# A change to a kernel

A Trainium2 kernel in Tile for eight cores. Each change is traced through the code before it is run; then its result is given, and at the end why.

## The inputs

From the reference program:

~~~python
kernel_name = 'mk_flamingo_gated_d1_seqx_r4_bbd7c3'
~~~

The reference program's inputs, by name, type and shape, before any split over the cores:

~~~text
x: bfloat16 [8, 256, 256]
ctx_1024: bfloat16 [8, 120, 256]
g_xattn: bfloat16 [1]
g_ffn: bfloat16 [1]
L0_xattn_Wq: bfloat16 [256, 256]
L0_xattn_bq: bfloat16 [256]
L0_xattn_Wk: bfloat16 [256, 256]
L0_xattn_bk: bfloat16 [256]
L0_xattn_Wv: bfloat16 [256, 256]
L0_xattn_bv: bfloat16 [256]
L0_ffn_router_w: bfloat16 [8, 256]
L0_ffn_gate_w: bfloat16 [8, 704, 256]
L0_ffn_up_w: bfloat16 [8, 704, 256]
L0_ffn_down_w: bfloat16 [8, 256, 704]
~~~

## The kernel

This version passes the check below.

~~~python
import concourse.bass as bass
import concourse.tile as tile
from concourse import mybir
from concourse.libnrt import PhysicalAddress, get_dma_mask_from_physical, logical_to_physical_core_id
BF = mybir.dt.bfloat16
F16 = mybir.dt.float16
F32 = mybir.dt.float32
ALU = mybir.AluOpType
ACT = mybir.ActivationFunctionType
AX = mybir.AxisListType
G = [list(range(8))]
CORES = ("core_a", "core_b", "hbm")
H, KV, I, E = 256, 120, 704, 8
A = 16
CAP = 2 * A
NS = E * CAP
SPINS1, SPINS2, SPINS3, SPINS4 = 1, 1, 4, 0
BIG = 4096.0
def input_shard_spec():
    return {
        "x": (CORES, None, None),
        "ctx_1024": (CORES, None, None),
        "L0_ffn_gate_w": (CORES, None, None),
        "L0_ffn_up_w": (CORES, None, None),
        "L0_ffn_down_w": (CORES, None, None),
    }
def kernel(tc: tile.TileContext, ins: dict, outs: list) -> None:
    nc = tc.nc
    pe, act, dve, pool, sp = nc.tensor, nc.scalar, nc.vector, nc.gpsimd, nc.sync
    out = outs[0]
    ET = mybir.EngineType
    order = {ET.PE, ET.Activation, ET.DVE, ET.Pool, ET.SP}
    with (
        tc.sbuf_pool(name="sb", bufs=1) as sb,
        tc.psum_pool(name="ps", bufs=1) as ps,
        tc.manual_schedule(engines=order),
    ):
        def st(shape, dt, name):
            return sb.tile(shape, dt, name=name)
        def pf(name):
            return ps.tile([128, 512], F32, name=name, tag="mm", bufs=6)
        def pb(name):
            return ps.tile([128, 1024], BF, name=name, tag="mm", bufs=6)
        disp = [st([128, E, 2 * CAP], BF, "disp%d" % t) for t in range(2)]
        yret = st([128, 2, 2, H], BF, "yret")
        gath = st([128, 2, 8, H], BF, "gath")
        idb = st([128, 128], BF, "idb")
        idf = st([128, 128], F32, "idf")
        oneb = st([128, 128], BF, "oneb")
        warm = st([128, 512], BF, "warm")
        epsb = st([128, 1], F32, "epsb")
        pool.memset(idb[:], 0.0)
        pool.affine_select(out=idb[:], in_=idb[:], pattern=[[1, 128]], compare_op=ALU.not_equal, fill=1.0, base=0, channel_multiplier=-1)
        with (
            tc.collective(replica_groups=G, shared_outs=[disp[0][:], disp[1][:], yret[:], gath[:]], sems=9) as cc,
        ):
            xs = st([128, 2, H], BF, "xs")
            cx = st([KV, H], BF, "cx")
            wq = st([128, 2, H], BF, "wq")
            wk = st([128, 2, H], BF, "wk")
            wv = st([128, 2, H], BF, "wv")
            wg = st([128, 5, H], BF, "wg")
            wu = st([128, 5, H], BF, "wu")
            wt = st([128, H], BF, "wt")
            wd = st([128, 2, I], BF, "wd")
            cb = st([128, 2, 2], BF, "cb")
            bk = st([128, 2], BF, "bk")
            bv = st([1, H], BF, "bv")
            wr = st([E, H], BF, "wr")
            gg = st([128, 2], BF, "gg")
            two = lambda t: t.rearrange("(t p) f -> p t f", p=128)
            col = lambda t: t.rearrange("(t p) -> p t", p=128)
            sp.dma_start(out=xs[:], in_=two(ins["x"][0]))
            act.dma_start(out=cx[:], in_=ins["ctx_1024"][0])
            sp.dma_start(out=wk[:], in_=two(ins["L0_xattn_Wk"][:]))
            act.dma_start(out=wq[:], in_=two(ins["L0_xattn_Wq"][:]))
            act.preload_act_table_set("natural_log_exp_and_others")
            sp.dma_start(out=bk[:], in_=col(ins["L0_xattn_bk"][:]))
            sp.dma_start(out=bv[:], in_=ins["L0_xattn_bv"][:].unsqueeze(0))
            sp.dma_start(out=wr[:], in_=ins["L0_ffn_router_w"][:])
            sp.dma_start(out=wv[:], in_=two(ins["L0_xattn_Wv"][:]))
            sp.dma_start(out=gg[:, 0:1], in_=ins["g_xattn"][:].unsqueeze(0).to_broadcast([128, 1]))
            sp.dma_start(out=gg[:, 1:2], in_=ins["g_ffn"][:].unsqueeze(0).to_broadcast([128, 1]))
            sp.dma_start(out=wg[:], in_=ins["L0_ffn_gate_w"][0, 0:640, :].rearrange("(t p) f -> p t f", p=128))
            sp.dma_start(out=wu[:], in_=ins["L0_ffn_up_w"][0, 0:640, :].rearrange("(t p) f -> p t f", p=128))
            sp.dma_start(out=wt[0:64, :], in_=ins["L0_ffn_up_w"][0, 640:704, :])
            sp.dma_start(out=wt[64:128, :], in_=ins["L0_ffn_gate_w"][0, 640:704, :])
            sp.dma_start(out=wd[:], in_=two(ins["L0_ffn_down_w"][0]))
            dve.memset(warm[:], 0.0)
            dve.memset(oneb[:], 1.0)
            dve.memset(idf[:], 0.0)
            dve.memset(epsb[:], 1e-5)
            a = st([128, 2, 6, NS], BF, "a")
            dT = st([128, 6, H], BF, "dT")
            dve.memset(a[64:128, :, 5, :], 0.0)
            dve.memset(dT[64:128, 5, :], 0.0)
            wrT = st([128, 2, E + 1], BF, "wrT")
            dve.memset(wrT[:, :, E], 1.0)
            tri = st([128, 128], BF, "tri")
            base_row = st([1, E], BF, "base_row")
            ttab = st([128, NS], F16, "ttab")
            tg = st([128, 2], F32, "tg")
            pool.affine_select(out=idf[:], in_=idf[:], pattern=[[1, 128]], compare_op=ALU.not_equal, fill=1.0, base=0, channel_multiplier=-1)
            pool.dma_start(out=cb[:, :, 1], in_=col(ins["L0_xattn_bq"][:]))
            pool.affine_select(out=tri[:], in_=oneb[:], pattern=[[1, 128]], compare_op=ALU.is_ge, fill=0.0, base=0, channel_multiplier=-1)
            pool.affine_select(out=tri[:], in_=tri[:], pattern=[[1, 128]], compare_op=ALU.not_equal, fill=-BIG, base=0, channel_multiplier=-1)
            pool.tensor_scalar(tg[:], gg[:], 20.0, -20.0, ALU.min, ALU.max)
            pool.iota(base_row[:], pattern=[[256, E]], base=int(BIG), channel_multiplier=0, allow_small_or_imprecise_dtypes=True)
            pool.iota(ttab[:].rearrange("p (j e a) -> p j e a", j=2, e=E), pattern=[[A, 2], [256, E], [1, A]], base=0, channel_multiplier=0, allow_small_or_imprecise_dtypes=True)
            x1_p = [ps.tile([128, 512], F32, name="x1_p%d" % t, tag="x1", bufs=2) for t in range(2)]
            spin_p = pf("spin_p")
            def spin(n):
                pe.matmul(spin_p[:, 0:n], lhsT=warm[:, 0:128], rhs=warm[:, 0:n], start=True, stop=True, skip_group_check=True)
            for i in range(4):
                spin(512)
            s6 = st([128, 2, 6], F32, "s6")
            mv1 = st([128, 2, 2], F32, "mv1")
            msd = st([128, 2, 2], F32, "msd")
            lnv = st([128, 2], F32, "lnv")
            rr = st([128, 2], F32, "rr")
            cT = st([128, 2, 128], BF, "cT")
            xT = st([128, 2, 256], BF, "xT")
            for ht in range(2):
                xT_p = pb("xT_p")
                for t in range(2):
                    pe.transpose(xT_p[:, t * 128:(t + 1) * 128], xs[:, t, ht * 128:(ht + 1) * 128], idb[:])
                act.copy(xT[:, ht, :], xT_p[:, 0:256])
            for t in range(2):
                dve.bn_stats(out=s6[:, t, :], in_=xs[:, t, :])
            cT_p = pb("cT_p")
            for ht in range(2):
                pe.transpose(cT_p[:, ht * 128: ht * 128 + KV], cx[:, ht * 128:(ht + 1) * 128], idb[0:KV, 0:KV])
            dve.tensor_copy(cT[:, :, 0:KV], cT_p[:, 0:256].rearrange("p (a b) -> p a b", a=2)[:, :, 0:KV])
            for t in range(2):
                dve.bn_aggr(out=mv1[:, t, :], in_=s6[:, t, :])
            act.activation(lnv[:], mv1[:, :, 1], ACT.Ln, bias=epsb[:], scale=1.0)
            act.activation(msd[:, :, 1], lnv[:], ACT.Exp, scale=0.5)
            act.activation(rr[:], lnv[:], ACT.Exp, scale=-0.5)
            dve.tensor_scalar(msd[:, :, 0], mv1[:, :, 0], -1.0, None, ALU.mult)
            spin(256)
            KT_p = pf("KT_p")
            for dt in range(2):
                for ht in range(2):
                    pe.matmul(KT_p[:, dt * 128: dt * 128 + KV], lhsT=wk[:, ht, dt * 128:(dt + 1) * 128], rhs=cT[:, ht, 0:KV], start=(ht == 0), stop=(ht == 1))
            KT = st([128, 2, 128], BF, "KT")
            dve.tensor_tensor(out=KT[:, :, 0:KV], in0=KT_p[:, 0:256].rearrange("p (a b) -> p a b", a=2)[:, :, 0:KV],
                              in1=bk[:].unsqueeze(2).to_broadcast([128, 2, KV]), op=ALU.add)
            cs_p = pf("cs_p")
            for dt in range(2):
                for ht in range(2):
                    pe.matmul(cs_p[:, dt:dt + 1], lhsT=wq[:, ht, dt * 128:(dt + 1) * 128], rhs=oneb[:, 0:1], start=(ht == 0), stop=(ht == 1))
            dve.tensor_copy(cb[:, :, 0], cs_p[:, 0:2])
            QT = st([128, 2, 256], BF, "QT")
            for dt in range(2):
                QT_p = pf("QT_p")
                for ht in range(2):
                    pe.matmul(QT_p[:, 0:256], lhsT=wq[:, ht, dt * 128:(dt + 1) * 128], rhs=xT[:, ht, :], start=(ht == 0), stop=(ht == 1))
                (dve.tensor_copy if dt else act.copy)(QT[:, dt, :], QT_p[:, 0:256])
            ms_p = pf("ms_p")
            for t in range(2):
                pe.transpose(ms_p[0:2, t * 128:(t + 1) * 128], msd[:, t, :], idf[:])
            msr = st([2, 256], F32, "msr")
            act.copy(msr[:], ms_p[0:2, 0:256])
            tgb = st([128, 2], F32, "tgb")
            act.activation(tg[:], tg[:], ACT.Exp, scale=2.0)
            pool.tensor_scalar(tg[:], tg[:], 1.0, None, ALU.add)
            sc_p = pf("sc_p")
            for dt in range(2):
                pe.matmul(sc_p[0:2, 0:KV], lhsT=cb[:, dt, :], rhs=KT[:, dt, 0:KV], start=(dt == 0), stop=(dt == 1))
            scr = st([2, 128], F32, "scr")
            dve.tensor_copy(scr[:, 0:KV], sc_p[0:2, 0:KV])
            wr_p = pb("wr_p")
            for ht in range(2):
                pe.transpose(wr_p[:, ht * E:(ht + 1) * E], wr[:, ht * 128:(ht + 1) * 128], idb[0:E, 0:E])
            wrR = st([128, 2, E], BF, "wrR")
            dve.tensor_copy(wrR[:].rearrange("p a b -> p (a b)"), wr_p[:, 0:2 * E])
            S_p = [pf("S_p%d" % t) for t in range(2)]
            for t in range(2):
                for dt in range(2):
                    pe.matmul(S_p[t][:, 0:KV], lhsT=QT[:, dt, t * 128:(t + 1) * 128], rhs=KT[:, dt, 0:KV], start=(dt == 0), stop=False)
            VT_p = pf("VT_p")
            VT = st([128, 2, 128], BF, "VT")
            vto = [VT_p[:, dt * 128: dt * 128 + KV] for dt in range(2)]
            for dt in range(2):
                for ht in range(2):
                    pe.matmul(vto[dt], lhsT=wv[:, ht, dt * 128:(dt + 1) * 128], rhs=cT[:, ht, 0:KV], start=(dt == 0 and ht == 0), stop=False, skip_group_check=True)
            for dt in range(2):
                pe.matmul(vto[dt], lhsT=bv[0:1, dt * 128:(dt + 1) * 128], rhs=oneb[0:1, 0:KV], start=False, stop=True, skip_group_check=True)
            dve.tensor_copy(VT[:, :, 0:KV], VT_p[:, 0:256].rearrange("p (a b) -> p a b", a=2)[:, :, 0:KV])
            dve.reciprocal(tg[:], tg[:])
            pool.tensor_scalar(tgb[:], tg[:], -2.0, 1.0, ALU.mult, ALU.add)
            pool.tensor_scalar(tgb[:, 0:1], tgb[:, 0:1], 1.0 / 16.0, None, ALU.mult)
            for t in range(2):
                pe.matmul(S_p[t][:, 0:KV], lhsT=msr[:, t * 128:(t + 1) * 128], rhs=scr[:, 0:KV], start=False, stop=True)
            ws_p = pf("ws_p")
            for ht in range(2):
                pe.matmul(ws_p[:, 0:E], lhsT=oneb[:], rhs=wrR[:, ht, :], start=(ht == 0), stop=(ht == 1))
            V_p = pf("V_p")
            V = st([KV, H], BF, "V")
            for ht in range(2):
                pe.matmul(V_p[0:KV, 0:H], lhsT=cT[:, ht, 0:KV], rhs=wv[:, ht, :], start=(ht == 0), stop=False)
            pe.matmul(V_p[0:KV, 0:H], lhsT=oneb[0:1, 0:KV], rhs=bv[:], start=False, stop=True)
            for t in range(2):
                pe.matmul(x1_p[t][:, 0:H], lhsT=idb[:], rhs=xs[:, t, :], start=True, stop=False, skip_group_check=True)
            for i in range(SPINS1):
                spin(512)
            def w_transposes(w, kt):
                w_p = pb("w_p")
                for it in range(5):
                    pe.transpose(w_p[:, it * 128:(it + 1) * 128], w[:, it, kt * 128:(kt + 1) * 128], idb[:])
                return w_p
            mx = st([128, 2], F32, "mx")
            nm = st([128, 2], F32, "nm")
            Pu = st([128, 2, 128], BF, "Pu")
            sm = st([128, 2], F32, "sm")
            rs = st([128, 2], F32, "rs")
            Pn = st([128, 2, 128], BF, "Pn")
            for t in range(2):
                dve.tensor_reduce(out=mx[:, t:t + 1], in_=S_p[t][:, 0:KV], axis=AX.X, op=ALU.max, negate=True)
                dve.tensor_mul(nm[:, t:t + 1], mx[:, t:t + 1], rr[:, t:t + 1])
                act.activation(Pu[:, t, 0:KV], S_p[t][:, 0:KV], ACT.Exp, bias=nm[:, t:t + 1], scale=rr[:, t:t + 1], accum_out=sm[:, t:t + 1])
            dve.scalar_tensor_tensor(out=wrT[:, :, 0:E], in0=ws_p[:, 0:E].unsqueeze(1).to_broadcast([128, 2, E]), scalar=-1.0 / H,
                                     in1=wrR[:], op0=ALU.mult, op1=ALU.add)
            for t in range(2):
                dve.reciprocal(rs[:, t:t + 1], sm[:, t:t + 1])
                dve.tensor_scalar(Pn[:, t, 0:KV], Pu[:, t, 0:KV], rs[:, t:t + 1], tgb[:, 0:1], ALU.mult, ALU.mult)
            act.copy(V[:], V_p[0:KV, 0:H])
            VW_p = pf("VW_p")
            for dt in range(2):
                pe.matmul(VW_p[0:KV, 0:E + 1], lhsT=VT[:, dt, 0:KV], rhs=wrT[:, dt, :], start=(dt == 0), stop=(dt == 1))
            VW = st([KV, E + 1], BF, "VW")
            act.copy(VW[:], VW_p[0:KV, 0:E + 1])
            lc_p = pf("lc_p")
            lg3 = lc_p[:, 0:2 * E + 2].rearrange("p (t e) -> p t e", t=2)
            cd3 = lc_p[:, 2 * E + 2:4 * E + 2].rearrange("p (t e) -> p t e", t=2)
            first = True
            for t in range(2):
                for ht in range(2):
                    pe.matmul(lg3[:, t, :], lhsT=xT[:, ht, t * 128:(t + 1) * 128], rhs=wrT[:, ht, :], start=first, stop=False, skip_group_check=True)
                    first = False
                pe.matmul(cd3[:, t, :], lhsT=oneb[0:1, :], rhs=base_row[:], start=False, stop=False, skip_group_check=True)
            gT = st([128, 2, 640], BF, "gT")
            uT = st([128, 2, 640], BF, "uT")
            tT = st([128, 2, 128], BF, "tT")
            PT = st([KV, 2, 128], BF, "PT")
            for t in range(2):
                PT_p = pb("PT_p")
                pe.transpose(PT_p[0:KV, 0:128], Pn[:, t, 0:KV], idb[:])
                dve.tensor_copy(PT[:, t, :], PT_p[0:KV, 0:128])
            gp0 = w_transposes(wg, 0)
            act.copy(gT[:, 0, :], gp0[:, 0:640])
            for i in range(SPINS4):
                spin(512)
            for t in range(2):
                pe.matmul(lg3[:, t, :], lhsT=PT[:, t, :], rhs=VW[:], start=False, stop=True, skip_group_check=True)
            for t in range(2):
                pe.matmul(x1_p[t][:, 0:H], lhsT=PT[:, t, :], rhs=V[:], start=False, stop=False, skip_group_check=True)
            gp1 = w_transposes(wg, 1)
            for i in range(SPINS2):
                spin(512)
            nm2 = st([128, 3], F32, "nm2")
            sq = st([128, H], F32, "sq")
            s62 = st([128, 6], F32, "s62")
            mv2 = st([128, 2, 2], F32, "mv2")
            lnv2 = st([128, 2], F32, "lnv2")
            r2 = st([128, 2], F32, "r2")
            lmax = st([128, 2], F32, "lmax")
            oh = st([128, 2, E], BF, "oh")
            slot = st([128, 2], F32, "slot")
            x1c = st([128, 2, H], BF, "x1c")
            P = st([128, 2, NS], BF, "P")
            P01 = st([128, 2, NS], BF, "P01")
            dve.tensor_scalar(nm2[:, 0:2], lg3[:, :, E], -1.0 / H, None, ALU.mult)
            dve.tensor_scalar(nm2[:, 2:3], lg3[:, 1, E:E + 1], -1.0 / (16 * H), None, ALU.mult)
            dve.tensor_reduce(out=lmax[:], in_=lg3[:, :, 0:E], axis=AX.X, op=ALU.max)
            dve.bn_stats(out=s62[:], in_=x1_p[0][:, 0:H])
            dve.tensor_tensor(out=oh[:], in0=lg3[:, :, 0:E], in1=lmax[:].unsqueeze(2).to_broadcast([128, 2, E]), op=ALU.is_equal)
            dve.bn_aggr(out=mv2[:, 0, :], in_=s62[:])
            act.activation(sq[:], x1_p[1][:, 0:H], ACT.Square, scale=1.0 / 16, bias=nm2[:, 2:3], accum_out=mv2[:, 1, 1:2])
            act.activation(x1c[:, 0, :], x1_p[0][:, 0:H], ACT.Identity, bias=nm2[:, 0:1])
            act.activation(lnv2[:], mv2[:, :, 1], ACT.Ln, bias=epsb[:], scale=1.0)
            act.activation(r2[:], lnv2[:], ACT.Exp, scale=-0.5)
            for t in range(2):
                pe.matmul(cd3[:, t, :], lhsT=tri[:], rhs=oh[:, t, :], start=False, stop=True, skip_group_check=True)
            dve.tensor_reduce(out=slot[:], in_=cd3, axis=AX.X, op=ALU.min)
            dve.tensor_scalar(x1c[:, 1, :], x1_p[1][:, 0:H], nm2[:, 1:2], None, ALU.add)
            for t in range(2):
                dve.tensor_scalar(P[:, t, :], ttab[:], slot[:, t:t + 1], r2[:, t:t + 1], ALU.is_equal, ALU.mult)
            for i in range(SPINS3):
                spin(512)
            xsend = [st([128, E, 2, CAP], BF, "xsend%d" % t) for t in range(2)]
            inc = []
            for t in range(2):
                for ht in range(2):
                    xe_p = pf("xe_p")
                    pe.matmul(xe_p[:, 0:NS], lhsT=x1c[:, t, ht * 128:(ht + 1) * 128], rhs=P[:, t, :], start=True, stop=True)
                    src = xe_p[:, 0:NS].rearrange("p (j e a) -> p j e a", j=2, e=E)
                    dst = xsend[t][:, :, ht, :].rearrange("p e (j a) -> p j e a", j=2)
                    (dve.tensor_copy if ht else act.copy)(dst, src)
                inc.append(cc.remote_dma_broadcast_einops(
                    disp[t][:], xsend[t][:].rearrange("p e a c -> p e (a c)"), remote_sem=cc.sems[t], rearrange="R p S f -> S p R f"))
            for t in range(2):
                pool.tensor_scalar(P01[:, t, :], ttab[:], slot[:, t:t + 1], None, ALU.is_equal)
            act.preload_act_table_set("silu_and_others")
            dve.tensor_copy(gT[:, 1, :], gp1[:, 0:640])
            tp = pb("tp")
            for kt in range(2):
                pe.transpose(tp[:, kt * 128:(kt + 1) * 128], wt[:, kt * 128:(kt + 1) * 128], idb[:])
            dve.tensor_copy(tT[:].rearrange("p a b -> p (a b)"), tp[:, 0:256])
            for kt in range(2):
                up = w_transposes(wu, kt)
                dve.tensor_copy(uT[:, kt, :], up[:, 0:640])
            dp = []
            for half in range(2):
                w_p = pb("w_p")
                dp.append(w_p)
                for q in range(3):
                    it = half * 3 + q
                    n = 128 if it < 5 else 64
                    for ht in range(2):
                        pe.transpose(w_p[0:n, (q * 2 + ht) * 128:(q * 2 + ht + 1) * 128], wd[:, ht, it * 128: it * 128 + n], idb[:])
            ysend = st([128, 2, 2, H], BF, "ysend")
            PTr = st([128, 2, 2, 128], BF, "PTr")
            y_p = {}
            def up_stage(t, its):
                rhs = [disp[t][:].rearrange("p s (k j a) -> p k j s a", k=2, j=2)[:, kt] for kt in range(2)]
                for it in its:
                    g_p = pf("g_p")
                    sg = sb.tile([128, NS], F32, name="sg", tag="sg", bufs=3)
                    if it == 5:
                        for kt in range(2):
                            pe.matmul(g_p[:, 0:NS], lhsT=tT[:, kt, :], rhs=rhs[kt], start=(kt == 0), stop=(kt == 1))
                        act.activation(sg[0:64, :], g_p[64:128, 0:NS], ACT.Silu)
                        dve.tensor_mul(a[0:64, t, 5, :], sg[0:64, :], g_p[0:64, 0:NS])
                    else:
                        u_p = pf("u_p")
                        for (o, wT) in ((g_p, gT), (u_p, uT)):
                            for kt in range(2):
                                pe.matmul(o[:, 0:NS], lhsT=wT[:, kt, it * 128:(it + 1) * 128], rhs=rhs[kt], start=(kt == 0), stop=(kt == 1))
                        act.activation(sg[:], g_p[:, 0:NS], ACT.Silu)
                        dve.tensor_mul(a[:, t, it, :], sg[:], u_p[:, 0:NS])
            def down_stage(t, j, its):
                if its[0] == 5:
                    y_p[t, j] = pf("y_p")
                for it in its:
                    pe.matmul(y_p[t, j][:, 0:H], lhsT=a[:, t, it, j * 128:(j + 1) * 128], rhs=dT[:, it, :], start=(it == 5), stop=(it == 4))
                if its[-1] == 4:
                    if j:
                        act.activation(ysend[:, t, j, :], y_p[t, j][:, 0:H], ACT.Copy, scale=tgb[:, 1:2])
                    else:
                        dve.tensor_scalar(ysend[:, t, j, :], y_p[t, j][:, 0:H], tgb[:, 1:2], None, ALU.mult)
            def send_y(t, j0, j1, sem):
                return cc.remote_dma_broadcast_einops(
                    yret[:, t, j0:j1, :], ysend[:, t, j0:j1, :], remote_sem=cc.sems[sem], rearrange="R (S a) j f -> S (R a) j f")
            fin = [st([128, H], BF, "fin%d" % t) for t in range(2)]
            def combine(t, js):
                for j in js:
                    pe.matmul(x1_p[t][:, 0:H], lhsT=PTr[:, t, j, :], rhs=yret[:, t, j, :], start=False, stop=(j == 1), skip_group_check=True)
                if js[-1] == 1:
                    act.copy(fin[t][:], x1_p[t][:, 0:H])
            def gather(t):
                for arm in tc.SwitchCoreId([ET.Pool, ET.SP], n=128):
                    r = arm.logical % 8
                    root = logical_to_physical_core_id(arm.logical - r)
                    me = arm.pa.phys
                    pa = PhysicalAddress.from_phys(root)
                    mask = get_dma_mask_from_physical(me, root) if me != root else 0xFFFF
                    cc.remote_dma(gath[:, t, r, :], fin[t][:],
                                  remote_sem=cc.sems[5 + t], local_sem=cc.sems[7 + t], pid=pa.pnc, routing_id=pa.rid, dma_engine_mask=mask)
                    if t == 1:
                        for u in range(2):
                            cc.wait_inc(cc.sems[7 + u], bin(mask).count("1"), acquire_for_writing=[fin[u][:]], block_collective=True)
                    if r == 0:
                        tot = 16 + sum(
                            bin(get_dma_mask_from_physical(logical_to_physical_core_id(arm.logical + q), me)).count("1") for q in range(1, 8))
                        cc.wait_inc(cc.sems[5 + t], tot, acquire=[gath[:, t]])
                        sp.dma_start(out=out.rearrange("r (t p) f -> p t r f", p=128)[:, t], in_=gath[:, t])
            def pt_stage(t):
                pt_p = pb("pt_p")
                for j in range(2):
                    pe.transpose(pt_p[:, j * 128:(j + 1) * 128], P01[:, t, j * 128:(j + 1) * 128], idb[:])
                act.copy(PTr[:, t].rearrange("p a b -> p (a b)"), pt_p[:, 0:256])
            cc.wait_inc(cc.sems[0], inc[0], acquire=[disp[0][:]])
            dve.tensor_copy(dT[:, 3:5, :].rearrange("p a b -> p (a b)"), dp[1][:, 0:512])
            dve.tensor_copy(dT[0:64, 5, :], dp[1][0:64, 512:768])
            up_stage(0, (5, 0, 1))
            act.copy(dT[:, 0:3, :].rearrange("p a b -> p (a b)"), dp[0][:, 0:768])
            up_stage(0, (2, 3))
            up_stage(0, (4,))
            cc.wait_inc(cc.sems[1], inc[1], acquire=[disp[1][:]])
            up_stage(1, (5,))
            down_stage(0, 0, (5, 0, 1, 2, 3))
            down_stage(0, 1, (5, 0, 1, 2, 3))
            down_stage(0, 0, (4,))
            down_stage(0, 1, (4,))
            inc_y0 = send_y(0, 0, 2, 2)
            up_stage(1, (0, 1))
            pt_stage(0)
            up_stage(1, (2, 3, 4))
            cc.wait_inc(cc.sems[2], inc_y0, acquire=[yret[:, 0]])
            combine(0, (0, 1))
            gather(0)
            down_stage(1, 0, (5, 0, 1, 2, 3, 4))
            inc_y1 = [send_y(1, 0, 1, 3)]
            down_stage(1, 1, (5, 0, 1, 2, 3, 4))
            inc_y1.append(send_y(1, 1, 2, 4))
            pt_stage(1)
            for j in range(2):
                cc.wait_inc(cc.sems[3 + j], inc_y1[j], acquire=[yret[:, 1, j, :]])
                combine(1, (j,))
            gather(1)
~~~

## The check

Each version is built for the chip and then run in the instruction-level simulator with its race detector on. The run must end, and the outputs must be finite and agree with the reference within bounds. A version can fail by a data race, a semaphore race, a deadlock, NaN or inf, wrong values, a read of memory that it has not written, or a refusal by the build. The simulator fills memory that was never written with NaN and refuses most reads of bytes that still belong to an earlier tile. Tile gives a tile its slot at its first write; tiles of one tag take their slots in the order in which the code first writes them, while other ready work may be reordered; a deadlock over slots is found when the kernel is built.

## Change 1, to the kernel above

~~~diff
--- before.py
+++ after.py
@@ -20,9 +20,6 @@
     return {
         "x": (CORES, None, None),
         "ctx_1024": (CORES, None, None),
-        "L0_ffn_gate_w": (CORES, None, None),
-        "L0_ffn_up_w": (CORES, None, None),
-        "L0_ffn_down_w": (CORES, None, None),
     }
 def kernel(tc: tile.TileContext, ins: dict, outs: list) -> None:
     nc = tc.nc
@@ -81,11 +78,14 @@
             sp.dma_start(out=wv[:], in_=two(ins["L0_xattn_Wv"][:]))
             sp.dma_start(out=gg[:, 0:1], in_=ins["g_xattn"][:].unsqueeze(0).to_broadcast([128, 1]))
             sp.dma_start(out=gg[:, 1:2], in_=ins["g_ffn"][:].unsqueeze(0).to_broadcast([128, 1]))
-            sp.dma_start(out=wg[:], in_=ins["L0_ffn_gate_w"][0, 0:640, :].rearrange("(t p) f -> p t f", p=128))
-            sp.dma_start(out=wu[:], in_=ins["L0_ffn_up_w"][0, 0:640, :].rearrange("(t p) f -> p t f", p=128))
-            sp.dma_start(out=wt[0:64, :], in_=ins["L0_ffn_up_w"][0, 640:704, :])
-            sp.dma_start(out=wt[64:128, :], in_=ins["L0_ffn_gate_w"][0, 640:704, :])
-            sp.dma_start(out=wd[:], in_=two(ins["L0_ffn_down_w"][0]))
+            def load_expert(e, wg, wu, wt, wd):
+                g, u, d = (ins["L0_ffn_%s_w" % n][bass.ds(e, 1)].rearrange("e a b -> (e a) b") for n in ("gate", "up", "down"))
+                sp.dma_start(out=wg[:], in_=g[0:640, :].rearrange("(t p) f -> p t f", p=128))
+                sp.dma_start(out=wu[:], in_=u[0:640, :].rearrange("(t p) f -> p t f", p=128))
+                sp.dma_start(out=wt[0:64, :], in_=u[640:704, :])
+                sp.dma_start(out=wt[64:128, :], in_=g[640:704, :])
+                sp.dma_start(out=wd[:], in_=two(d))
+            load_expert(sp.partition_id(), wg, wu, wt, wd)
             dve.memset(warm[:], 0.0)
             dve.memset(oneb[:], 1.0)
             dve.memset(idf[:], 0.0)
@@ -282,10 +282,16 @@
             act.activation(r2[:], lnv2[:], ACT.Exp, scale=-0.5)
             for t in range(2):
                 pe.matmul(cd3[:, t, :], lhsT=tri[:], rhs=oh[:, t, :], start=False, stop=True, skip_group_check=True)
+            ct3 = lc_p[:, 4 * E + 2:6 * E + 2]
+            pe.matmul(ct3, lhsT=oneb[:], rhs=oh[:].rearrange("p t e -> p (t e)"), start=False, stop=True, skip_group_check=True)
             dve.tensor_reduce(out=slot[:], in_=cd3, axis=AX.X, op=ALU.min)
+            cmax = st([128, 1], F32, "cmax")
+            full = st([128, 1], mybir.dt.int32, "full")
+            dve.tensor_reduce(out=cmax[:], in_=ct3, axis=AX.X, op=ALU.max)
             dve.tensor_scalar(x1c[:, 1, :], x1_p[1][:, 0:H], nm2[:, 1:2], None, ALU.add)
             for t in range(2):
                 dve.tensor_scalar(P[:, t, :], ttab[:], slot[:, t:t + 1], r2[:, t:t + 1], ALU.is_equal, ALU.mult)
+            dve.tensor_scalar(full[:], cmax[:], float(CAP), None, ALU.is_gt)
             for i in range(SPINS3):
                 spin(512)
             xsend = [st([128, E, 2, CAP], BF, "xsend%d" % t) for t in range(2)]
@@ -319,6 +325,73 @@
                     n = 128 if it < 5 else 64
                     for ht in range(2):
                         pe.transpose(w_p[0:n, (q * 2 + ht) * 128:(q * 2 + ht + 1) * 128], wd[:, ht, it * 128: it * 128 + n], idb[:])
+            fg = st([128, 5, H], BF, "fg")
+            fu = st([128, 5, H], BF, "fu")
+            ft = st([128, H], BF, "ft")
+            fd = st([128, 2, I], BF, "fd")
+            fgT = st([128, 2, 640], BF, "fgT")
+            fuT = st([128, 2, 640], BF, "fuT")
+            ftT = st([128, 2, 128], BF, "ftT")
+            fdT = st([128, 6, H], BF, "fdT")
+            fa = st([128, 6, 256], BF, "fa")
+            fsg = st([128, 256], F32, "fsg")
+            xnT = st([128, 2, 256], BF, "xnT")
+            dg = st([128, 128], BF, "dg")
+            ebase = st([128, E], F32, "ebase")
+            msk = st([128, 2, E], F32, "msk")
+            mlo = st([128, E], F32, "mlo")
+            fy = st([128, H], BF, "fy")
+            over = nc.values_load(full[0:1, 0:1], engines=(ET.PE, ET.Activation, ET.DVE, ET.SP, ET.Pool), min_val=0, max_val=1)
+            with tc.If(over != 0, preferred_fallthrough_block=False):
+                pool.iota(ebase[:], pattern=[[256, E]], base=0, channel_multiplier=0, allow_small_or_imprecise_dtypes=True)
+                dve.memset(fa[64:128, 5, :], 0.0)
+                dve.memset(fdT[64:128, 5, :], 0.0)
+                for t in range(2):
+                    dve.tensor_scalar(mlo[:], ebase[:], -1.0, slot[:, t:t + 1], ALU.mult, ALU.add)
+                    dve.tensor_scalar(msk[:, t, :], mlo[:], float(CAP), None, ALU.is_ge)
+                    dve.tensor_scalar(mlo[:], mlo[:], 256.0, tgb[:, 1:2], ALU.is_lt, ALU.mult)
+                    dve.tensor_mul(msk[:, t, :], msk[:, t, :], mlo[:])
+                    dve.tensor_scalar(dg[:], idb[:], r2[:, t:t + 1], None, ALU.mult)
+                    for ht in range(2):
+                        xt_p = pf("xt_p")
+                        pe.matmul(xt_p[:, 0:128], lhsT=x1c[:, t, ht * 128:(ht + 1) * 128], rhs=dg[:], start=True, stop=True)
+                        dve.tensor_copy(xnT[:, ht, t * 128:(t + 1) * 128], xt_p[:, 0:128])
+                with tc.For_i(0, E, 1) as e:
+                    load_expert(e, fg, fu, ft, fd)
+                    for kt in range(2):
+                        for (w, wT) in ((fg, fgT), (fu, fuT)):
+                            w_p = w_transposes(w, kt)
+                            dve.tensor_copy(wT[:, kt, :], w_p[:, 0:640])
+                    w_p = pb("w_p")
+                    for kt in range(2):
+                        pe.transpose(w_p[:, kt * 128:(kt + 1) * 128], ft[:, kt * 128:(kt + 1) * 128], idb[:])
+                    dve.tensor_copy(ftT[:].rearrange("p a b -> p (a b)"), w_p[:, 0:256])
+                    for it in range(6):
+                        n = 128 if it < 5 else 64
+                        w_p = pb("w_p")
+                        for ht in range(2):
+                            pe.transpose(w_p[0:n, ht * 128:(ht + 1) * 128], fd[:, ht, it * 128: it * 128 + n], idb[:])
+                        dve.tensor_copy(fdT[0:n, it, :], w_p[0:n, 0:256])
+                    for it in range(6):
+                        g_p = pf("g_p")
+                        if it == 5:
+                            for kt in range(2):
+                                pe.matmul(g_p[:, 0:256], lhsT=ftT[:, kt, :], rhs=xnT[:, kt, :], start=(kt == 0), stop=(kt == 1))
+                            act.activation(fsg[0:64, :], g_p[64:128, 0:256], ACT.Silu)
+                            dve.tensor_mul(fa[0:64, 5, :], fsg[0:64, :], g_p[0:64, 0:256])
+                        else:
+                            u_p = pf("u_p")
+                            for (o, wT) in ((g_p, fgT), (u_p, fuT)):
+                                for kt in range(2):
+                                    pe.matmul(o[:, 0:256], lhsT=wT[:, kt, it * 128:(it + 1) * 128], rhs=xnT[:, kt, :], start=(kt == 0), stop=(kt == 1))
+                            act.activation(fsg[:], g_p[:, 0:256], ACT.Silu)
+                            dve.tensor_mul(fa[:, it, :], fsg[:], u_p[:, 0:256])
+                    for t in range(2):
+                        fy_p = pf("fy_p")
+                        for it in range(6):
+                            pe.matmul(fy_p[:, 0:H], lhsT=fa[:, it, t * 128:(t + 1) * 128], rhs=fdT[:, it, :], start=(it == 0), stop=(it == 5))
+                        dve.tensor_scalar(fy[:], fy_p[:, 0:H], msk[:, t, bass.ds(e, 1)], None, ALU.mult)
+                        pe.matmul(x1_p[t][:, 0:H], lhsT=idb[:], rhs=fy[:], start=False, stop=False, skip_group_check=True)
             ysend = st([128, 2, 2, H], BF, "ysend")
             PTr = st([128, 2, 2, 128], BF, "PTr")
             y_p = {}
~~~

### Trace

1. Hunks in order.
- `input_shard_spec`: three entries removed, so gate, up and down arrive with all experts.
- `load_expert`: the five weight loads into `wg`, `wu`, `wt`, `wd`, now indexed `bass.ds(e, 1)`, called with `sp.partition_id()`.
- `ct3`: columns 34 to 49 of `lc_p` (tag "mm"), one new matmul, a max into `cmax`, a compare into int32 `full`.
- Before `ysend`: sixteen SBUF tiles, a register load of `full`, a `tc.If`, a `tc.For_i` over 8 experts using "mm" tiles, and additions into `x1_p[t]`.
- No semaphore of `cc.sems` is touched.

2. Weight shapes. `ins["L0_ffn_gate_w"][bass.ds(e, 1)]` is [1, 704, 256] and becomes [704, 256]. Rows 0:640 fill `wg` [128, 5, 256], rows 640:704 fill half of `wt`. Down is [1, 256, 704] to [256, 704], and `two(d)` gives [128, 2, 704]. These match the removed lines at index 0. `g, u, d` are DRAM sides, so the dynamic index steps no SBUF partition. The same names are filled, still on `sp`, before any transpose reads them.

3. Does the loaded expert match the destination of the tokens? The old shard gave core r expert r. The new one gives `sp.partition_id()`. `xsend` is dispatched by "R p S f -> S p R f" over group position, and `gather` uses `arm.logical % 8`. The definition of `partition_id` is not printed; whether it is the logical index cannot be shown here. The group is `range(8)`, which fits a logical id. This stays an open risk of wrong values.

4. The count matmul. lg3 holds columns 0 to 17, cd3 18 to 33, ct3 34 to 49; all inside 512. Only the first lg3 matmul has `start=first` true; it clears the bits of the whole bank over all four quadrants. No matmul before the new one writes columns 34 to 49, so with `start=False` it overwrites, as the Trainium skill's PSUM page states for a clear bit. Out is [128, 16]: lhsT `oneb` [128, 128], rhs `oh` [128, 16]. Every row holds the 16 counts per (t, e). The sum of ones is exact in fp32.

5. Is there a bank conflict between the ct3 write and the DVE reads of `lc_p`? The `is_equal` read of lg3 precedes, since `oh` feeds the matmul. `dve.tensor_reduce(out=slot[:]...)` follows in code on the same tensor, and Tile orders same-bank pairs of two engines. The `cmax` read reads ct3 itself. All are ordered.

6. `full` is 1 when a count exceeds 32. `ttab` covers 256e + 16j + a, j in 0..1 and a in 0..15, hence ranks 0 to 31. So rank 32 is the first dropped, and a count of 32 drops nothing. The threshold is exact. `values_load` reads partition 0, written by the DVE compare; Tile supplies the dependence. A comparison result of 0 or 1 fits the stated bounds and int32.

7. Slots of "mm" during the If. `spin_p` is last used in the SPINS3 loop, `lc_p` last read by `cmax`, `gp1`, `tp` and each `up` are copied out before. Held across are `dp[0]` and `dp[1]`, read after the block. That leaves four of six. Inside: `xt_p` needs one at a time; `w_p` is copied after each fill; `g_p` plus `u_p` needs two; `fy_p` one. Could `dp` block a rotation? The passing text keeps `spin_p` alive past well over six later tiles of the tag, and slots are allocated from a free pool. There is no slot cycle.

8. Space: fg, fu, fgT, fuT at 2560 each, fd 2816, fdT and fa 3072 each, fsg and xnT 1024 each, the rest about 2 KiB; roughly 23 KiB more. The other tiles are a few tens of KiB, far below 208 KiB.

9. Reads of unwritten bytes in the branch. For `it == 5`, `fa[64:128, 5, :]` and `fdT[64:128, 5, :]` are memset before the loop; rows 0:64 are written inside. `xnT` gets ht 0,1 and t 0,1. `ftT` and `fsg[0:64]` precede their reads. `w_p[0:n, 0:256]` for it = 5 reads 64 rows, and 64 were transposed. `dg`, `msk`, `mlo` and `ebase` are all written first. Nothing unwritten is read.

10. Loop trips: e = 0 loads expert 0 into `fg`..`fd`; e = 3 reuses the same buffers; e = 7 ends. Does the next load overtake the last trip's PE reads? The default back edge drains and is an all-engine barrier. Within a trip, DMA-to-transpose waits are Tile's. `fy` is rewritten for t = 1 after the t = 0 matmul reads it, a tracked dependence.

11. Values if taken. `xnT` is x1c scaled by r2, transposed: out[h, token]. `msk` is nonzero for slot − 256e in [32, 256), times `tgb[:, 1:2]`. So a token of expert e with rank 40 gets the gated result once; its `P01` row is zero, because `ttab` lacks its slot. The matmul into `x1_p[t]` uses `start=False`, and its bits over columns 0:256 were set earlier; it accumulates. `x1_p[0]`, `x1_p[1]` have finished their other readers by tracked order, and `combine` adds later.

12. Not taken: `x1_p` is unchanged, and later code reads none of the f-tiles. Do cores that differ in the branch hang? The block contains no remote send or `cc.wait_inc`; a slower core only delays its peers. With 128 tokens over 8 experts a mean of 16 makes skipping likely, but the inputs do not show it.

13. Operand legality. Pool does only `iota` into SBUF. DVE takes at most one PSUM tensor per instruction. `msk[:, t, bass.ds(e, 1)]` is a [128, 1] pointer scalar at a register offset, 4-byte aligned; the Trainium skill does not say whether a pointer scalar may carry a register offset. Matmul outputs are at most 256 fp32 columns. The Silu calls follow the preload of the silu set.

14. Weighing. No certain fault appears. The risks are builder acceptance of the runtime indices and the meaning of `partition_id`, neither settled by printed lines. The riskiest access is the new write into `lc_p`, closed by the single `start=first` and untouched columns 34 to 49. The forecast is a pass.

Verdict before the run: it passes the check (chance of passing: 72 in 100).

### Result

The version deadlocked.

~~~text
concourse.bass_interp.DeadlockException: Deadlock detected!
Tile xt_p_467 (needed by I-458, BassTileConditionalBlock from kernel.py::345) is waiting for a slot of tag 'mm' of pool 'ps' (bufs=6); only 2 of that tag's slots are held (by w_p_414, w_p_421), but this control-flow block can't start until as many are free as its body uses.
If the tiles on a line above must be live at the same time, raise bufs= for their tag or give some of them another tag.
Core 0, ins I-624, InstRemoteWaitInc from kernel.py::456 deadlocked waiting for instruction I-458, BassTileConditionalBlock from kernel.py::345 to start in instruction I-624
Core 0, ins I-625, InstTensorCopy from kernel.py::457 deadlocked waiting for instruction I-458, BassTileConditionalBlock from kernel.py::345 to start in instruction I-625
Core 0, ins I-626, InstTensorCopy from kernel.py::458 deadlocked waiting for instruction I-625, InstTensorCopy from kernel.py::457 to start in instruction I-626
Core 0, ins I-629, InstMatmult from kernel.py::405 deadlocked waiting for instruction I-624, InstRemoteWaitInc from kernel.py::456 to complete in instruction I-629
Core 0, ins I-629, InstMatmult from kernel.py::405 deadlocked waiting for instruction I-458, BassTileConditionalBlock from kernel.py::345 to start in instruction I-629
Core 0, ins I-629, InstMatmult from kernel.py::405 deadlocked waiting for instruction I-612, InstMatmult from kernel.py::392 to start in instruction I-629
Core 0, ins I-629, InstMatmult from kernel.py::405 deadlocked waiting for instruction I-482, InstMatmult from kernel.py::357 to start in instruction I-629
Core 0, ins I-630, InstMatmult from kernel.py::405 deadlocked waiting for instruction I-624, InstRemoteWaitInc from kernel.py::456 to complete in instruction I-630
Core 0, ins I-630, InstMatmult from kernel.py::405 deadlocked waiting for instruction I-612, InstMatmult from kernel.py::392 to start in instruction I-630
[cut]
~~~

## Trying a fix

The message says that `xt_p_467`, needed by block I-458 (line 345, the `tc.If`), lacks a slot of "mm", though only `w_p_414` and `w_p_421` are held. These are likely `dp[0]` and `dp[1]`, filled before the block. Their readers, the three `dT` copies, stand after it; I-625 (457) and I-626 (458), the copies of `dp[1]`, wait for I-458. The block in turn waits for their slots. Step 7 counted tiles live at one moment, but the block must start with as many free slots as its body uses: four were too few, and `bufs=6` caps the need. The added `tc.If` line closes the circle. A repair must empty both tiles first. Raising `bufs` is impossible: six "mm" and two "x1" banks fill PSUM. The message is cut.

~~~diff
--- before.py
+++ after.py
@@ -326,4 +326,7 @@
                     for ht in range(2):
                         pe.transpose(w_p[0:n, (q * 2 + ht) * 128:(q * 2 + ht + 1) * 128], wd[:, ht, it * 128: it * 128 + n], idb[:])
+            dve.tensor_copy(dT[:, 3:5, :].rearrange("p a b -> p (a b)"), dp[1][:, 0:512])
+            dve.tensor_copy(dT[0:64, 5, :], dp[1][0:64, 512:768])
+            act.copy(dT[:, 0:3, :].rearrange("p a b -> p (a b)"), dp[0][:, 0:768])
             fg = st([128, 5, H], BF, "fg")
             fu = st([128, 5, H], BF, "fu")
@@ -455,8 +458,5 @@
                 act.copy(PTr[:, t].rearrange("p a b -> p (a b)"), pt_p[:, 0:256])
             cc.wait_inc(cc.sems[0], inc[0], acquire=[disp[0][:]])
-            dve.tensor_copy(dT[:, 3:5, :].rearrange("p a b -> p (a b)"), dp[1][:, 0:512])
-            dve.tensor_copy(dT[0:64, 5, :], dp[1][0:64, 512:768])
             up_stage(0, (5, 0, 1))
-            act.copy(dT[:, 0:3, :].rearrange("p a b -> p (a b)"), dp[0][:, 0:768])
             up_stage(0, (2, 3))
             up_stage(0, (4,))
~~~

With the three copies ahead of the `tc.If`, both held tiles are released before the block, so all six slots can be free and the body can need no more. The copies read only earlier transposes and write `dT`, which the block never touches; no bytes are added. The nested loop needs its own slots, but each `xt_p` is copied out before it. What may still show is a fault hidden behind the build stop: `partition_id` or the register-offset scalar. A pass is more likely. Chance of passing: 79 in 100.

The patched version passed the check.

The run confirms that, with the `dT` copies ahead of the block, it gets its slots; it did not run on a chip. The patch cures the fault for the check and keeps the change, giving up only those copies' later places. One wording is too strong: "A repair must empty both tiles first", since a body using at most four slots would also fit.

## Why change 1 failed

The message supplies the rule: a control-flow block "can't start until as many are free as its body uses". Traced once, the body makes 28 'mm' tiles: four `xt_p`, eleven `w_p`, six `g_p`, five `u_p`, two `fy_p`. The number that the builder reserves is not printed; it is more than the four that were free and, since the patched version builds with `bufs=6`, at most six, so the builder does not ask for one slot per tile. Before the change no block stood between the fill and the read of `dp`, so nothing claimed several slots at once.

On a chip. The build stops while the instructions are being ordered, so no program exists and nothing reaches a chip.

The trace in hindsight. Step 7 counted the held tiles rightly, "That leaves four of six", then judged the body tile by tile: "`xt_p` needs one at a time; `w_p` is copied after each fill". It assumed that the block could start and reuse slots as straight-line code does, and closed with "There is no slot cycle". Its appeal to `spin_p` concerned a tile used outside any control flow.

Two printed places could have raised the doubt: the many calls of `pf` and `pb` under the `tc.If` against four free slots, and the only readers of `dp`, which stood after the block. A block scheduled as one unit cannot let those copies run in its middle; the exact reservation rule comes from the message.

Step 14 ranked the `lc_p` write as the riskiest access and left this fault out. The call that step 3 left open, `load_expert(sp.partition_id(), wg, wu, wt, wd)`, is unchanged in the patched version, so the check found no fault in it. The taken branch is not shown to have run.

To carry over. When, in a `tc.manual_schedule` region that orders all engines, a change puts a `tc.If` or another control-flow block between the fill and the last read of tiles that the block's body does not use but whose tag it also uses, count the tag's slots that these tiles hold across the block and check that the rest cover as many as the body uses before it starts; reading the held tiles out before the block frees their slots.
